# A change to a kernel

A Trainium2 kernel in Tile for eight cores. Each change is traced through the code before it is run; then its result is given, and at the end why.

## The inputs

From the reference program:

~~~python
kernel_name = 'mk_decoder_postln_d1_seqx_r2_44c2c3'
~~~

The reference program's inputs, by name, type and shape, before any split over the cores:

~~~text
x: bfloat16 [2, 1024, 512]
ctx_1024: bfloat16 [2, 2048, 512]
L0_attn_Wq: bfloat16 [512, 512]
L0_attn_bq: bfloat16 [512]
L0_attn_Wk: bfloat16 [512, 512]
L0_attn_bk: bfloat16 [512]
L0_attn_Wv: bfloat16 [512, 512]
L0_attn_bv: bfloat16 [512]
L0_attn_Wo: bfloat16 [512, 512]
L0_attn_bo: bfloat16 [512]
L0_xattn_wq: bfloat16 [512, 512]
L0_xattn_wk: bfloat16 [512, 512]
L0_xattn_wv: bfloat16 [512, 512]
L0_xattn_wo: bfloat16 [512, 512]
L0_xattn_bo: bfloat16 [512]
L0_ffn_router_w: bfloat16 [512, 8]
L0_ffn_router_b: bfloat16 [8]
L0_ffn_w1: bfloat16 [8, 512, 1024]
L0_ffn_b1: bfloat16 [8, 1024]
L0_ffn_w2: bfloat16 [8, 1024, 512]
L0_ffn_b2: bfloat16 [8, 512]
~~~

## The kernel

This version passes the check below. Parts that the changes do not touch are left out, as marked.

~~~python
from contextlib import ExitStack
import numpy as np
import functools
import itertools
import concourse.bass as bass
import concourse.tile as tile
from concourse import mybir
from concourse.libnrt import PhysicalAddress, get_dma_mask_from_physical, logical_to_physical_core_id
from concourse.kernels.custom_comms.operand import DstId, remote_transfer
BF = mybir.dt.bfloat16
F16 = mybir.dt.float16
F32 = mybir.dt.float32
# ... lines 13 to 15 left out
ACTF = mybir.ActivationFunctionType
AX = mybir.AxisListType
D = 512
H = 16
HD = 32
NE = 8
# ... lines 22 to 24 left out
CAP = 640.0
SCALE = HD ** -0.5
GROUPS = [list(range(8))]
W = 256
# ... lines 29 to 31 left out
def peers(slot):
    phys = [logical_to_physical_core_id(lg, slot, trn_type="TRN2") for lg in range(NODE)]
    table = {}
    for lg, ps in enumerate(phys):
        quad = [(1, phys[lg ^ 1], 0xFFFF), (2, phys[lg ^ 2], 0x00FF), (3, phys[lg ^ 3], 0xFF00)]
        for _, pd, m in quad:
            assert get_dma_mask_from_physical(ps, pd) & m == m
        p0 = phys[lg - lg % 8]
        free = get_dma_mask_from_physical(ps, p0)
        use = [e for e in range(16) if free >> e & 1][:8]
        assert len(use) == 8
        table[ps] = (lg % 8, tuple(quad), (p0, sum(1 << e for e in use)))
    return tuple(table[p] for p in range(NODE))
def arms(tc, engines):
    same = peers(0) == peers(1)
    for arm in tc.SwitchCoreId(engines, n=NODE if same else 4 * NODE):
        yield peers(arm.node_id_4 & 1)[arm.pa.phys]
def transfer(dst_phys, mask, sem, src, dst):
    pa = PhysicalAddress.from_phys(dst_phys)
    return remote_transfer(
        dst_ids=[DstId(rid=pa.rid, pnc=pa.pnc)], dma_engine_mask=mask, remote_sem=sem.sem, src=src, dst=dst
# ... lines 53 to 58 left out
def kernel(tc, ins, outs):
    nc = tc.nc
    PE, ACT, DVE, POOL, SP = nc.tensor, nc.scalar, nc.vector, nc.gpsimd, nc.sync
    EPE, EACT, EDVE, EPOOL = (
# ... lines 63 to 69 left out
    with es:
        const = es.enter_context(tc.sbuf_pool(name="const", bufs=1))
        ps_es = ExitStack()
        ps0_es = ExitStack()
        ps0 = ps0_es.enter_context(tc.psum_pool(name="ps0", bufs=8))
        def ps_m(dt=F32):
            n = 512 if dt == F32 else 1024
            return ps0.tile([128, n], dt, name="b", tag="b", bufs=8)
        persist = es.enter_context(tc.sbuf_pool(name="persist", bufs=1))
        work = es.enter_context(tc.sbuf_pool(name="work", bufs=2))
        rt = es.enter_context(tc.sbuf_pool(name="rt", bufs=1))
        attn_es = ExitStack()
        attn = attn_es.enter_context(tc.sbuf_pool(name="attn", bufs=1, side="right"))
        Ko = attn.tile([128, 4, 512], F16, name="Ko")
        Vo = attn.tile([128, 4, H, HD + 1], F16, name="Vo")
        Kr = attn.tile([128, 3, 4 * 512], F16, name="Kr")
        Vr = attn.tile([128, 3, 4 * H * (HD + 1)], F16, name="Vr")
        stage_es = ExitStack()
        stage = stage_es.enter_context(tc.sbuf_pool(name="stage", bufs=1))
        idb_d = nc.inline_tensor(np.eye(128, dtype=np.float32), name="c_eye")
        ident = stage.tile([128, 128], BF, name="ident")
        identh = const.tile([128, 128], F16, name="identh")
        identf = const.tile([128, 128], F32, name="identf")
        xn = stage.tile([128, 2, D], BF, name="xn")
        ones_w = stage.tile([128, D], BF, name="ones_w")
        brow2 = stage.tile([2, 2, D], BF, name="brow2")
        brow = stage.tile([1, 2, D], BF, name="brow")
# ... lines 97 to 99 left out
        ACT.dma_start(out=xn[:], in_=ins["x"][0].rearrange("(a p) c -> p a c", p=128))
        DVE.tensor_copy(ident[:], identf[:])
        DVE.tensor_copy(identh[:], identf[:])
        def load_w(name, eng):
            t = stage.tile([128, 4, D], BF, name="n_" + name, tag="nat", bufs=6)
# ... lines 105 to 111 left out
        load_row(brow[:, 0, :], "L0_attn_bv", ACT)
        ctxn = stage.tile([128, 4, D], BF, name="ctxn")
# ... lines 114 to 118 left out
        load_row(brow[:, 1, :], "L0_attn_bo", SP)
        wqn = load_w("L0_xattn_wq", SP)
        ones_b = const.tile([128, 128], BF, name="ones_b")
        ones_f = const.tile([1, 128], F32, name="ones_f")
        mone = const.tile([128, 1], F32, name="mone")
        DVE.memset(ones_b[:], 1.0)
        DVE.memset(mone[:], -1.0)
        POOL.memset(ones_f[:], 1.0)
        low_d = nc.inline_tensor(np.triu(np.ones((128, 128), np.float32), 1), name="c_low")
        low = const.tile([128, 128], BF, name="low")
        lowf = stage.tile([128, 128], F32, name="lowf")
# ... lines 130 to 133 left out
        iota = stage.tile([128, 512], F32, name="iota")
        iotah = const.tile([128, 512], F16, name="iotah")
        ltm_d = nc.inline_tensor(
            np.triu(np.ones((8, 8), np.float32), 1).T.copy().reshape(8, 8), name="c_ltm"
        )
        ltm = const.tile([1, 8], F32, name="ltm")
        woT = attn.tile([128, 4, D], BF, name="woT")
        call = rt.tile([1, 8, NE], F32, name="call")
        xbo = persist.tile([1, D], BF, name="xbo")
        rw = persist.tile([128, 4, NE], F32, name="rw")
        csn = persist.tile([128, NE], F32, name="csn")
        rbb = persist.tile([128, NE], F32, name="rbb")
        mhalf = persist.tile([128, 1], F32, name="mhalf")
        eps = persist.tile([128, 1], F32, name="eps")
        kint = persist.tile([1, 3], I32, name="kint")
        POOL.memset(mhalf[:], -0.5)
        POOL.memset(eps[:], 1e-5)
        for i, c in enumerate([1, W, 4]):
            POOL.memset(kint[:, i : i + 1], c)
        rwb = persist.tile([128, 4, NE], BF, name="rwb")
        rb = persist.tile([1, NE], BF, name="rb")
# ... lines 155 to 162 stand in the diff
            POOL.memset(qbd[:, i], 0.0)
        POOL.memset(Vo[:, :, :, HD : HD + 1], 1.0)
        flip = [0]
        def evac(o, i):
            flip[0] ^= 1
            if flip[0]:
                ACT.copy(o, i)
            else:
                DVE.tensor_copy(o, i)
        def split_tiles(name, tag):
            return [stage.tile([128, 2, D], BF, name=f"{name}{i}", tag=f"{tag}{i}") for i in range(2)]
        def transpose_w(wn, dst, on_act=(0, 1)):
            for h in range(2):
                pt = ps_m(BF)
# ... lines 177 to 182 left out
        def copy_by(on_act, o, i):
            if on_act:
                ACT.copy(o, i)
            else:
                DVE.tensor_copy(o, i)
        def ln_stats(src):
            st = work.tile([128, 6], F32, name="ln_st")
            mv = work.tile([128, 2], F32, name="ln_mv")
            rs = work.tile([128, 2], F32, name="ln_rs")
            DVE.bn_stats(st[:], src)
            DVE.bn_aggr(mv[:], st[:])
            POOL.tensor_tensor(rs[:, 0:1], mv[:, 1:2], eps[:], ALU.add)
            POOL.tensor_tensor(rs[:, 1:2], rs[:, 0:1], mhalf[:], ALU.pow)
            return mv, rs
        def ln_apply(eng, d, src, mv, rs):
            eng.tensor_scalar(d, src, mv[:, 0:1], rs[:, 1:2], ALU.subtract, ALU.mult)
        def send(cc, sem, src, dst, ds):
            for rank, qd, _ in arms(tc, [EPOOL]):
                cc.remote_dma_fused([transfer(pd, m, sem, src, dst[:, d - 1, :]) for d, pd, m in qd if d in ds])
            cc.wait_inc(sem, 16, acquire=[dst[:, d - 1, :] for d in ds])
        _, (k1, kW, k4) = nc.values_load_multi_w_load_instructions(
            kint[0:1, 0:3],
            engines=[EPE, EACT, EDVE],
            min_val=1,
            max_val=W,
# ... lines 208 to 210 left out
        manual.enter_context(tc.manual_schedule(engines={EPE, EACT, EDVE, EPOOL}))
        def warm(n):
            pw = ps_m()
            for i in range(n):
                PE.matmul(pw[:], lhsT=ones_w[:, 0:128], rhs=ones_w[:], start=(i == 0), stop=(i == n - 1))
# ... lines 216 to 218 left out
        xT = stage.tile([128, 4, 256], BF, name="xT")
        pt = ps_m(BF)
        v = pt[:].rearrange("p (k a c) -> p k a c", k=4, a=2)
        for k in range(4):
            for a in range(2):
                PE.transpose(v[:, k, a, :], xn[:, a, k * 128 : (k + 1) * 128], ident[:])
# ... lines 225 to 229 left out
        phik = stage.tile([128, 2, D], BF, name="phik")
        va1 = stage.tile([128, 2, H, HD + 1], BF, name="va1")
        POOL.memset(va1[:, :, :, HD : HD + 1], 1.0)
# ... lines 233 to 235 left out
        for a in range(2):
            pk = ps_m()
            PE.matmul(pk[:], lhsT=ones_b[0:2, :], rhs=brow2[:, 0, :], start=True, stop=False)
            for k in range(4):
                PE.matmul(pk[:], lhsT=xT[:, k, a * 128 : (a + 1) * 128], rhs=WkT[k // 2][:, k % 2, :], start=False, stop=(k == 3))
            ek = stage.tile([128, D], F32, name="ek", bufs=2)
            DVE.tensor_scalar_min(ek[:], pk[:], 1.0)
            ACT.activation(ek[:], ek[:], ACTF.Exp, bias=mone[:])
            eks.append((ek, pk))
        pv = []
        for a in range(2):
            pv.append(ps_m())
            PE.matmul(pv[a][:], lhsT=ones_b[0:1, :], rhs=brow[:, 0, :], start=True, stop=False)
# ... lines 249 to 251 left out
            ACT.copy(va1[:, a, :, 0:HD], pv[a][:].rearrange("p (h e) -> p h e", h=H))
        WqT = split_tiles("WqT", "wt0")
        transpose_w(Wqn, WqT)
        kvr = stage.tile([128, 3, 4 * (HD + 1)], F32, name="kvr")
        kvm = stage.tile([128, 4, HD + 1], F32, name="kvm")
        pkv = [ps_m() for _ in range(2)]
# ... lines 258 to 272 left out
        cc_es = es.enter_context(ExitStack())
        cc = cc_es.enter_context(
            tc.collective(replica_groups=GROUPS, shared_outs=[kvr[:], Kr[:], Vr[:], call[:]], sems=7)
        )
        send(cc, cc.sems[0], kvm[:].rearrange("p g e -> p (g e)"), kvr[:], [1])
        send(cc, cc.sems[1], kvm[:].rearrange("p g e -> p (g e)"), kvr[:], [2, 3])
# ... lines 279 to 284 left out
        phiq = [stage.tile([128, 2, 256], BF, name=f"phiq{i}") for i in range(2)]
        bd = stage.tile([128, 4, 132], BF, name="bd")
        POOL.memset(bd[:], 0.0)
        pqs, eqs = [], []
        for half in range(2):
# ... lines 290 to 296 left out
            eq = stage.tile([128, 512], F32, name="eq", bufs=2)
            DVE.tensor_scalar_min(eq[:], pq[:], 1.0)
            ACT.activation(eq[:], eq[:], ACTF.Exp, bias=mone[:])
            pqs.append(pq)
            eqs.append(eq)
# ... lines 302 to 305 left out
        def kproj(g):
# ... lines 307 to 309 left out
            ACT.copy(Ko[:, g, :], p[:])
        def vproj(a, ps_mm):
            p = ps_mm()
# ... lines 313 to 315 left out
        t0 = stage.tile([128, 4 * 33], F32, name="t0")
        t1 = stage.tile([128, 4, 33], F32, name="t1")
# ... lines 318 to 320 left out
            DVE.tensor_add(t0[:], kvr[:, 0, :], kvr[:, 1, :])
            DVE.tensor_add(t1f, t1f, t0[:])
            for j in range(4):
                r = slice(32 * j, 32 * j + 32)
                DVE.tensor_copy(bd[r, :, 33 * j : 33 * j + 33], t1[r, :, :])
        x1T = stage.tile([128, 4, 256], F16, name="x1T")
        def stage1(a, act, ps_mm):
            ts = slice(a * 128, (a + 1) * 128)
            pn = [ps_mm(), ps_mm()]
# ... lines 330 to 335 stand in the diff
            for b in range(2):
                DVE.tensor_scalar_max(dm[:, b], nd[b][:, :, :, 32], 1e-6)
            DVE.reciprocal(dm[:], dm[:])
            for b in range(2):
                DVE.tensor_mul(
                    at[:, 2 * b : 2 * b + 2], nd[b][:, :, :, 0:32], dm[:, b].unsqueeze(3).to_broadcast([128, 2, 4, 32])
                )
            yield
            pt = ps_mm(F16)
            for g in range(4):
                PE.transpose(pt[:, g * 128 : (g + 1) * 128], at[:, g].rearrange("p j e -> p (j e)"), identh[:])
# ... lines 347 to 367 stand in the diff
                for k in range(4):
                    PE.matmul(
                        pq[:, 0:128],
                        lhsT=wqT[k // 2][:, k % 2, g * 128 : (g + 1) * 128],
                        rhs=x1T[:, k, ts],
                        start=(k == 0),
                        stop=(k == 3),
                    )
# ... lines 376 to 381 stand in the diff
                v = pt[:].rearrange("p (k a c) -> p k a c", k=2, a=4)
                for k in range(2):
                    for a in range(4):
                        PE.transpose(v[:, k, a, :], won[:, a, (2 * half + k) * 128 : (2 * half + k + 1) * 128], ident[:])
                DVE.tensor_copy(woT[:, 2 * half : 2 * half + 2, :].rearrange("p k c -> p (k c)"), pt[:])
                yield
            pt = ps_mm(BF)
            PE.transpose(pt[:, 0:64], b1n[:], ident[0:64, 0:64])
            DVE.tensor_copy(b1f[:].rearrange("p e a -> p (e a)"), pt[:, 0:64])
            DVE.tensor_copy(low[:], lowf[:])
            DVE.tensor_copy(rw[:], rwb[:])
            yield
            pt = ps_mm()
# ... lines 395 to 403 stand in the diff
        transpose_w(Won, WoT, (1, 1))
        next(s0)
        kproj(0)
        next(s0)
        kproj(1)
        next(s0)
        transpose_w(wqn, wqT, (1, 1))
        kproj(2)
        kproj(3)
        Kof = Ko[:].rearrange("p g c -> p (g c)")
        send(cc, cc.sems[2], Kof, Kr[:], [1])
# ... lines 415 to 422 stand in the diff
        ACT.dma_start(out=iota[:], in_=iota_d[:, :])
        ACT.dma_start(out=rwb[:], in_=ins["L0_ffn_router_w"].rearrange("(a p) e -> p a e", p=128))
        ACT.dma_start(out=rb[:], in_=ins["L0_ffn_router_b"].rearrange("(a e) -> a e", a=1))
        ACT.dma_start(out=b1n[:], in_=ins["L0_ffn_b1"].rearrange("e (a p) -> (e a) p", p=128))
        ACT.dma_start(out=b2[:], in_=ins["L0_ffn_b2"][:, :])
        ACT.dma_start(out=ltm[:], in_=ltm_d[bass.ds(nc.scalar.partition_id(), 1), :])
        ps0_es.close()
        psum = ps_es.enter_context(tc.psum_pool(name="psum", bufs=2))
        def ps_s(dt=F32):
            return psum.tile([128, 1024], dt, name="s", tag="s", bufs=2)
        def ps_mm(dt=F32):
            n = 512 if dt == F32 else 1024
            return psum.tile([128, n], dt, name="mm", tag="mm", bufs=2)
        def ps_av():
            return psum.tile([128, 512], F32, name="av", tag="av", bufs=2)
# ... lines 438 to 444 left out
        def ktile(ct, g):
            s, c = ct // 4, ct % 4
            kk = Ko[:, g] if s == 0 else Krv[:, s - 1, g]
# ... lines 448 to 451 left out
        S, P, av = {}, {}, {}
        ofull = work.tile([128, 2, H, HD], F16, name="ofull", bufs=1)
        dens = work.tile([128, 2, H], F32, name="dens", bufs=1)
# ... lines 455 to 459 left out
        for u, (a, g, _) in enumerate(order):
            first.setdefault((a, g // 2), u)
            last[a, g // 2] = u
        def qk(u):
            a, g, cc_ = order[u]
            S[u] = ps_s()
            for c in range(2):
                PE.matmul(
                    S[u][:, c * 512 : (c + 1) * 512],
# ... lines 469 to 473 left out
            P[u] = work.tile([128, 2, 4, 128], BF, name="P", tag="P", bufs=3)
            ACT.activation(P[u][:].rearrange("p c j q -> p (c j q)"), S[u][:], ACTF.Exp, scale=SCALE)
        def pv_(u):
# ... lines 477 to 491 left out
            if u == last[key]:
                h0 = 8 * (g // 2)
                avv = t[:, 0:264].rearrange("p (h e) -> p h e", h=8)
                rc = work.tile([128, 8, 1], F32, name="rc")
                DVE.tensor_copy(dens[:, a, h0 : h0 + 8], avv[:, :, 32])
                DVE.reciprocal(rc[:], dens[:, a, h0 : h0 + 8].unsqueeze(2))
                DVE.tensor_mul(ofull[:, a, h0 : h0 + 8, :], avv[:, :, 0:32], rc[:].to_broadcast([128, 8, 32]))
        okn = rt.tile([1, 1], I32, name="okn")
        def check():
            lim = work.tile([128, 2, H], F32, name="lim", bufs=1)
            cnt = work.tile([128, 1], F32, name="cnt", bufs=1)
            cntb = work.tile([128, 1], BF, name="cntb", bufs=1)
            DVE.tensor_scalar(lim[:], dens[:], 1e-25, 1e30, ALU.max, ALU.min)
            DVE.scalar_tensor_tensor(lim[:], lim[:], 1.0, dens[:], ALU.mult, ALU.is_equal, accum_out=cnt[:])
            DVE.tensor_copy(cntb[:], cnt[:])
            pc = ps_s()
            PE.matmul(pc[0:1, 0:1], lhsT=cntb[:], rhs=ones_b[:, 0:1], start=True, stop=True)
            DVE.tensor_copy(okn[:], pc[0:1, 0:1])
        def exact(ai, gi, ji):
            h = gi * 4 + ji
            q = qbd[:].rearrange("p a g j q -> p (a g j q)")[:, bass.ds(ai * 2048 + h * 128, 128)]
            m = work.tile([128, 4], F32, name="xm", bufs=1)
            sc = []
            for i in range(2):
                sc.append(ps_s())
                for c in range(2):
                    slot = 2 * i + c
                    kk = Ko[:].rearrange("p g c -> p (g c)") if slot == 0 else Kr[:, slot - 1]
                    PE.matmul(sc[i][:, c * 512 : (c + 1) * 512], lhsT=q, rhs=kk[:, bass.ds(gi * 512, 512)], start=True, stop=True)
                DVE.reduce_max(m[:, i : i + 1], sc[i][:], axis=AX.X)
# ... lines 522 to 524 left out
            for i in range(2):
                pf = work.tile([128, 1024], F16, name="xP", tag="P", bufs=3)
                ACT.activation(pf[:], sc[i][:], ACTF.Exp, scale=SCALE, bias=m[:, 3:4])
                t = ps_mm(F16)
                for c in range(8):
                    PE.transpose(t[:, c * 128 : (c + 1) * 128], pf[:, c * 128 : (c + 1) * 128], identh[:])
                pt.append(work.tile([128, 1024], F16, name="xPT", tag="P", bufs=3))
                DVE.tensor_copy(pt[i][:], t[:])
            o = ps_av()
            for ct in range(16):
                s_, c = ct // 4, ct % 4
                v = Vo[:, c].rearrange("p h e -> p (h e)") if s_ == 0 else Vr[:, s_ - 1, c * 528 : (c + 1) * 528]
                PE.matmul(
                    o[:, 0:33],
                    lhsT=pt[ct // 8][:, (ct % 8) * 128 : (ct % 8 + 1) * 128],
                    rhs=v[:, bass.ds(h * 33, 33)],
                    start=(ct == 0),
                    stop=(ct == 15),
                )
            rc = work.tile([128, 1], F32, name="xrc", bufs=1)
            DVE.reciprocal(rc[:], o[:, 32:33])
            ofl = ofull[:].rearrange("p a h e -> p (a h e)")
            DVE.tensor_scalar_mul(ofl[:, bass.ds(ai * 512 + h * 32, 32)], o[:, 0:32], rc[:])
        mask = [rt.tile([128, NE], BF, name=f"mask{a}") for a in range(2)]
        m1 = [rt.tile([128, NE], F32, name=f"m1{a}") for a in range(2)]
        rank = [rt.tile([128, NE], F32, name=f"rank{a}") for a in range(2)]
# ... lines 551 to 614 stand in the diff
            DVE.scalar_tensor_tensor(t[:], E[:], 1.0, mask[a][:], ALU.mult, ALU.mult, accum_out=Z[:, 1:2])
            DVE.scalar_tensor_tensor(dd[:], Z[:, 0:1], 1e-9, Z[:, 1:2], ALU.mult, ALU.max)
            DVE.reciprocal(dd[:], dd[:])
            DVE.tensor_scalar_mul(wgt[a][:], t[:], dd[:])
        ncnt = rt.tile([1, NE], I32, name="ncnt")
# ... lines 620 to 628 stand in the diff
        qk(1)
        vproj(1, ps_mm)
        for u in range(64):
            if u + 2 < 64:
                qk(u + 2)
            if u == 0:
                vproj(2, ps_mm)
            if u == 1:
                vproj(3, ps_mm)
                send(cc, cc.sems[4], Vof, Vr[:], [1])
                send(cc, cc.sems[5], Vof, Vr[:], [2, 3])
# ... lines 640 to 646 stand in the diff
                for e in range(NE):
                    W1b[e] = late.tile([128, 4, F], BF, name=f"W1_{e}", tag=f"W1_{e}")
# ... lines 649 to 663 stand in the diff
            min_val=0,
            max_val=4096,
            skip_runtime_bounds_check_because="a sum of 4096 zeros and ones",
        )
        with tc.If(okv < OK_ALL):
            with tc.For_i(0, 2, 1) as ai:
                with tc.For_i(0, 4, 1) as gi:
                    with tc.For_i(0, 4, 1) as ji:
                        exact(ai, gi, ji)
# ... lines 673 to 678 stand in the diff
        moe_es = ExitStack()
        moe = moe_es.enter_context(tc.sbuf_pool(name="moe", bufs=1, side="right"))
        psum2 = es.enter_context(tc.psum_pool(name="psum2", bufs=2))
        def ps_h(dt=F32):
            n = 1024 if dt == F32 else 2048
            return psum2.tile([128, n], dt, name="h", tag="h", bufs=2)
        def ps_e(dt=F32):
            n = 1024 if dt == F32 else 2048
# ... lines 687 to 696 stand in the diff
            )
            for eng in (PE, ACT, DVE):
                for q in range(2):
                    eng.move_shape(
                        [eng.shape_register(4 * q + i) for i in range(4)],
                        [[(k1, ns[4 * q + i]), (k1, k1), (k1, k1), (k1, k1)] for i in range(4)],
                    )
            for q in range(2):
# ... lines 705 to 710 left out
            def onehot(e):
                Dm[e] = moe.tile([128, 2, W], BF, name="Dm", bufs=3)
                for a in range(2):
                    DVE.tensor_scalar(
                        sh(DVE, Dm[e][:, a, :], e), sh(DVE, iotah[:, 0:W], e), rm[a][:, e : e + 1], None, ALU.is_equal
                    )
            def dispatch(e):
                p = ps_e()
                for d in range(4):
                    for a in range(2):
                        PE.matmul(
                            sh(PE, p[:, d * W : (d + 1) * W], e),
                            lhsT=x2b[:, a, d * 128 : (d + 1) * 128],
                            rhs=sh(PE, Dm[e][:, a, :], e),
                            start=(a == 0),
                            stop=(a == 1),
                        )
                XT[e] = moe.tile([128, 4, W], BF, name="XT", bufs=3)
                DVE.tensor_copy(
                    sh(DVE, XT[e][:], 8 + e), sh(DVE, p[:].rearrange("p (d s) -> p d s", d=4), 8 + e)
                )
            def up(e):
                hT[e] = moe.tile([128, 8, W], BF, name="hT", bufs=2)
                for half in range(2):
                    p = ps_h()
                    for fl in range(4):
                        f = 4 * half + fl
                        for k in range(4):
                            PE.matmul(
                                sh(PE, p[:, fl * W : (fl + 1) * W], e),
# ... lines 741 to 745 left out
                    for fl in range(4):
                        f = 4 * half + fl
                        ACT.activation(
                            sh(ACT, hT[e][:, f, :], e),
                            sh(ACT, p[:, fl * W : (fl + 1) * W], e),
                            ACTF.Gelu,
                            bias=b1f[:, e, f : f + 1],
                        )
            def down(e):
                p = ps_e()
                for d in range(4):
                    for f in range(8):
                        PE.matmul(
                            sh(PE, p[:, d * W : (d + 1) * W], e),
                            lhsT=w2(e)[:, f, d * 128 : (d + 1) * 128],
                            rhs=sh(PE, hT[e][:, f, :], e),
                            start=(f == 0),
                            stop=(f == 7),
# ... lines 764 to 770 stand in the diff
                    PE.matmul(pc[0:NE, 0:1], lhsT=mask[a][:], rhs=ones_b[:, 0:1], start=(a == 0), stop=(a == 1))
                ncol = rt.tile([NE, 128], F32, name="ncol")
                DVE.tensor_copy(ncol[:], pc[0:NE, 0:1].to_broadcast([NE, 128]))
                PE.matmul(pc[:, 512 : 512 + NE], lhsT=ncol[:], rhs=lt8[:], start=True, stop=True)
                DVE.tensor_copy(off[:], pc[:, 512 : 512 + NE])
# ... lines 776 to 788 stand in the diff
            CT, wkT_ = {}, {}
            def bases():
                cm = rt.tile([1, NE], F32, name="cm")
                cw = rt.tile([1, 8, NE], F32, name="cw")
                DVE.tensor_mul(cw[:], call[:], ltm[:].unsqueeze(2).to_broadcast([1, 8, NE]))
                DVE.reduce_sum(cm[:], cw[:].rearrange("p r e -> p e r"), axis=AX.X)
                pb = ps_e()
                PE.matmul(pb[:, 0:NE], lhsT=ones_f[0:1, :], rhs=cm[:], start=True, stop=True)
                DVE.tensor_copy(base[:], pb[:, 0:NE])
            def prepare(a):
                gr = work.tile([128, NE], F32, name="gr")
                wk = work.tile([128, NE], F32, name="wk")
                wkb = work.tile([128, NE], F16, name="wkb")
# ... lines 802 to 817 stand in the diff
                DVE.tensor_scalar(c1[:], iotah[:], sc[:, 0:1], sc[:, 2:3], ALU.is_equal, ALU.mult)
                DVE.tensor_scalar(c2[:], iotah[:], sc[:, 1:2], sc[:, 3:4], ALU.is_equal, ALU.mult)
                DVE.tensor_add(cb[:], c1[:], c2[:])
                yield
                pt = ps_e(F16)
                for k in range(4):
                    PE.transpose(pt[:, k * 128 : (k + 1) * 128], cb[:, k * 128 : (k + 1) * 128], identh[:])
                PE.transpose(pt[0:NE, 1024:1152], wkb[:], identh[:])
                CT[a] = fin.tile([128, 512], F16, name="CT", bufs=2)
# ... lines 827 to 860 stand in the diff
            copy_by(st % 2, eoS[st][:], pt[:, 0:512])
# ... lines 862 to 881 stand in the diff
                for rk, _, (p0, m0) in arms(tc, [EPOOL, mybir.EngineType.SP]):
                    cc.remote_dma_fused([transfer(p0, m0, cc.sems[a], mine[a][:], every[a][:, rk, :])])
                    if rk == 0:
                        cc.wait_inc(cc.sems[a], 64, acquire=[every[a][:]])
                        SP.dma_start(out=of[a], in_=every[a][:])
~~~

## The check

Each version is built for the chip and then run in the instruction-level simulator with its race detector on. The run must end, and the outputs must be finite and agree with the reference within bounds. A version can fail by a data race, a semaphore race, a deadlock, NaN or inf, wrong values, a read of memory that it has not written, or a refusal by the build. The simulator fills memory that was never written with NaN and refuses most reads of bytes that still belong to an earlier tile. Tile gives a tile its slot at its first write; tiles of one tag take their slots in the order in which the code first writes them, while other ready work may be reordered; a deadlock over slots is found when the kernel is built.

## Change 1, to the kernel above

~~~diff
--- before.py
+++ after.py
@@ -155,8 +155,9 @@
         b1n = stage.tile([64, 128], BF, name="b1n")
         b1f = persist.tile([128, NE, 8], F32, name="b1f")
         b2 = persist.tile([NE, D], BF, name="b2")
-        x1 = attn.tile([128, 2, D], F32, name="x1")
-        x2 = persist.tile([128, 2, D], F32, name="x2")
+        x1h = attn.tile([128, 2, D], F16, name="x1h")
+        x1l = attn.tile([128, 2, D], F16, name="x1l")
+        x2l = persist.tile([128, 2, D], BF, name="x2l")
         x2b = persist.tile([128, 2, D], BF, name="x2b")
         qbd = attn.tile([128, 2, 4, 4, 128], F16, name="qbd")
         for i in range(2):
@@ -330,6 +331,9 @@
             for g in range(4):
                 o0 = (g % 2) * 132
                 PE.matmul(pn[g // 2][:, o0 : o0 + 132], lhsT=phiq[g // 2][:, g % 2, ts], rhs=bd[:, g, :], start=True, stop=True)
+            py = ps_mm()
+            PE.matmul(py[:], lhsT=ones_b[0:1, :], rhs=brow[:, 1, :], start=True, stop=False)
+            PE.matmul(py[:], lhsT=identh[:], rhs=xn[:, a, :], start=False, stop=False)
             at = stage.tile([128, 4, 4, 32], F16, name="at", bufs=2)
             dm = work.tile([128, 2, 2, 4], F32, name="dm")
             nd = [pn[b][:, 0:264].rearrange("p (g j e) -> p g j e", g=2, j=4) for b in range(2)]
@@ -347,21 +351,17 @@
             aT = stage.tile([128, 4, 128], F16, name="aT", bufs=2)
             DVE.tensor_copy(aT[:].rearrange("p g t -> p (g t)"), pt[:, 0:512])
             yield
-            py = ps_mm()
-            PE.matmul(py[:], lhsT=ones_b[0:1, :], rhs=brow[:, 1, :], start=True, stop=False)
             for g in range(4):
                 PE.matmul(py[:], lhsT=aT[:, g, :], rhs=WoT[g // 2][:, g % 2, :], start=False, stop=(g == 3))
-            y = work.tile([128, D], F32, name="y")
-            DVE.tensor_add(y[:], py[:], xn[:, a, :])
-            x1b = stage.tile([128, D], F16, name="x1b", bufs=2)
-            mv, rs = ln_stats(y[:])
-            ln_apply(DVE, x1b[:], y[:], mv, rs)
-            ln_apply(DVE, x1[:, a, :], y[:], mv, rs)
+            mv, rs = ln_stats(py[:])
+            ln_apply(DVE, x1h[:, a, :], py[:], mv, rs)
             yield
             pt = ps_mm(F16)
             for k in range(4):
-                PE.transpose(pt[:, k * 128 : (k + 1) * 128], x1b[:, k * 128 : (k + 1) * 128], identh[:])
+                PE.transpose(pt[:, k * 128 : (k + 1) * 128], x1h[:, a, k * 128 : (k + 1) * 128], identh[:])
             DVE.tensor_copy(x1T[:, :, ts], pt[:, 0:512].rearrange("p (k c) -> p k c", k=4))
+            x1f = stage.tile([128, D], F32, name="x1f", bufs=2)
+            ln_apply(DVE, x1f[:], py[:], mv, rs)
             for g in range(4):
                 yield
                 pq = ps_mm()
@@ -376,6 +376,8 @@
                 for j in range(4):
                     r = slice(32 * j, 32 * j + 32)
                     copy_by(act and g % 2, qbd[r, a, g, j, :], pq[r, 0:128])
+            yield
+            DVE.tensor_tensor(x1l[:, a, :], x1f[:], x1h[:, a, :], ALU.subtract)
         def late_consts():
             for half in range(2):
                 pt = ps_mm(BF)
@@ -395,9 +397,10 @@
             for k in range(4):
                 PE.matmul(pt[:, 0:NE], lhsT=ones_b[:], rhs=rwb[:, k, :], start=(k == 0), stop=(k == 3))
             PE.matmul(pt[:, NE : 2 * NE], lhsT=ones_b[0:1, :], rhs=rb[:], start=True, stop=True)
-            DVE.tensor_scalar_mul(csn[:], pt[:, 0:NE], -1.0)
+            DVE.tensor_scalar_mul(csn[:], pt[:, 0:NE], -1.0 / D)
+            DVE.tensor_tensor(rw[:], rw[:], csn[:].unsqueeze(1).to_broadcast([128, 4, NE]), ALU.add)
             DVE.tensor_copy(rbb[:], pt[:, NE : 2 * NE])
-            DVE.tensor_copy(iotah[:], iota[:])
+            DVE.tensor_scalar_add(iotah[:], iota[:], 1.0)
             DVE.tensor_copy(iota8[:], iota[:, 0:NE])
         s0 = stage1(0, True, ps_m)
         sum_kv()
@@ -415,8 +418,8 @@
         send(cc, cc.sems[3], Kof, Kr[:], [2, 3])
         next(s0)
         transpose_w(wvn, wvT, (1, 1))
-        for _ in s0:
-            pass
+        for _ in range(4):
+            next(s0)
         ACT.dma_start(out=xbo[:], in_=ins["L0_xattn_bo"].rearrange("(a c) -> a c", a=1))
         ACT.dma_start(out=lowf[:], in_=low_d[:, :])
         ACT.dma_start(out=lt8[:], in_=lt8_d[:, :])
@@ -551,64 +554,102 @@
         rm = [rt.tile([128, NE], F32, name=f"rm{a}") for a in range(2)]
         wgt = [rt.tile([128, NE], F32, name=f"wgt{a}") for a in range(2)]
         nrow = rt.tile([1, NE], F32, name="nrow")
-        def finish(a, act):
-            pt = ps_mm(F16)
+        lgs = [rt.tile([128, NE], F32, name=f"lg{a}") for a in range(2)]
+        mxs = [rt.tile([128, 8], F32, name=f"mx{a}") for a in range(2)]
+        Zs = [rt.tile([128, 2], F32, name=f"Z{a}") for a in range(2)]
+        def keep_warm(n):
+            pw = ps_s()
+            for i in range(n):
+                PE.matmul(pw[:, 0:512], lhsT=identh[:], rhs=Ko[:, 0], start=(i == 0), stop=(i == n - 1))
+        def finish(a, act, extra=None):
             ov = ofull[:, a].rearrange("p h e -> p (h e)")
-            for k in range(4):
-                PE.transpose(pt[:, k * 128 : (k + 1) * 128], ov[:, k * 128 : (k + 1) * 128], identh[:])
-            oT = work.tile([128, 512], F16, name="oT")
-            DVE.tensor_copy(oT[:], pt[:, 0:512])
+            oT = [work.tile([128, 256], F16, name=f"oT{i}", bufs=1) for i in range(2)]
+            def turn(i):
+                pt = ps_mm(F16)
+                for k in range(2):
+                    c = 2 * i + k
+                    PE.transpose(pt[:, k * 128 : (k + 1) * 128], ov[:, c * 128 : (c + 1) * 128], identh[:])
+                DVE.tensor_copy(oT[i][:], pt[:, 0:256])
+            def project(i):
+                for k in range(2):
+                    g = 2 * i + k
+                    PE.matmul(py[:], lhsT=oT[i][:, k * 128 : (k + 1) * 128], rhs=woT[:, g, :], start=False, stop=(g == 3))
+            turn(0)
             yield
             py = ps_mm()
-            for g in range(4):
-                PE.matmul(py[:], lhsT=oT[:, g * 128 : (g + 1) * 128], rhs=woT[:, g, :], start=(g == 0), stop=False)
-            PE.matmul(py[:], lhsT=ones_b[0:1, :], rhs=xbo[:], start=False, stop=True)
+            PE.matmul(py[:], lhsT=ones_b[0:1, :], rhs=xbo[:], start=True, stop=False)
+            PE.matmul(py[:], lhsT=identh[:], rhs=x1h[:, a, :], start=False, stop=False)
+            PE.matmul(py[:], lhsT=identh[:], rhs=x1l[:, a, :], start=False, stop=False)
+            project(0)
+            yield
+            turn(1)
+            if act:
+                keep_warm(1)
+            yield
+            project(1)
             y = work.tile([128, D], F32, name="y")
-            DVE.tensor_add(y[:], py[:], x1[:, a, :])
-            mv, rs = ln_stats(y[:])
-            ln_apply(DVE, x2b[:, a, :], y[:], mv, rs)
-            ln_apply(POOL, x2[:, a, :], y[:], mv, rs)
+            if act:
+                ACT.copy(y[:], py[:])
+                keep_warm(2)
+            mv, rs = ln_stats(py[:])
+            if not act:
+                DVE.tensor_copy(y[:], py[:])
+            if extra:
+                extra()
             yield
             pt = ps_mm()
             for k in range(4):
                 PE.transpose(pt[:, k * 128 : (k + 1) * 128], y[:, k * 128 : (k + 1) * 128], identf[:])
             yT = work.tile([128, 512], F32, name="yT", bufs=1)
             copy_by(act, yT[:], pt[:])
+            nb = work.tile([128, 1], F32, name="nb")
+            if act:
+                keep_warm(1)
+                DVE.scalar_tensor_tensor(nb[:], mv[:, 0:1], -1.0, rs[:, 1:2], ALU.mult, ALU.mult)
+                ACT.activation(x2b[:, a, :], py[:], ACTF.Identity, scale=rs[:, 1:2], bias=nb[:])
+            else:
+                ln_apply(DVE, x2b[:, a, :], y[:], mv, rs)
             yield
             pl = ps_mm()
             for k in range(4):
                 PE.matmul(pl[:, 0:NE], lhsT=yT[:, k * 128 : (k + 1) * 128], rhs=rw[:, k, :], start=(k == 0), stop=(k == 3))
-            lt = work.tile([128, NE], F32, name="lt")
-            lg = rt.tile([128, NE], F32, name=f"lg{a}")
-            mx = rt.tile([128, 8], F32, name=f"mx{a}")
+            lg, mx = lgs[a], mxs[a]
             ix = work.tile([128, 8], U32, name="ix")
             ixf = work.tile([128, 2], F32, name="ixf")
-            DVE.scalar_tensor_tensor(lt[:], csn[:], mv[:, 0:1], pl[:, 0:NE], ALU.mult, ALU.add)
-            DVE.scalar_tensor_tensor(lg[:], lt[:], rs[:, 1:2], rbb[:], ALU.mult, ALU.add)
+            DVE.scalar_tensor_tensor(lg[:], pl[:, 0:NE], rs[:, 1:2], rbb[:], ALU.mult, ALU.add)
             DVE.max(mx[:], lg[:])
             DVE.max_index(ix[:], mx[:], lg[:])
             DVE.tensor_copy(ixf[:], ix[:, 0:2])
             DVE.tensor_scalar(m1[a][:], iota8[:], ixf[:, 0:1], None, ALU.is_equal)
             DVE.scalar_tensor_tensor(mask[a][:], iota8[:], ixf[:, 1:2], m1[a][:], ALU.is_equal, ALU.add)
-            nm = work.tile([128, 1], F32, name="nm")
-            E = work.tile([128, NE], F32, name="E")
-            Z = rt.tile([128, 2], F32, name=f"Z{a}")
-            DVE.tensor_scalar_mul(nm[:], mx[:, 0:1], -1.0)
-            ACT.activation(E[:], lg[:], ACTF.Exp, bias=nm[:], accum_out=Z[:, 0:1])
+            x2f = work.tile([128, D], F32, name="x2f", bufs=1)
+            ln_apply(POOL, x2f[:], y[:], mv, rs)
+            POOL.tensor_tensor(x2l[:, a, :], x2f[:], x2b[:, a, :], ALU.subtract)
+            if act:
+                keep_warm(4)
             yield
             pr = ps_mm()
+            if a == 1:
+                pn = ps_mm()
+                for i in range(2):
+                    PE.matmul(pn[0:1, 0:NE], lhsT=ones_b[:, 0:1], rhs=mask[i][:], start=(i == 0), stop=(i == 1))
             PE.matmul(pr[:, 0:NE], lhsT=low[:], rhs=mask[a][:], start=True, stop=(a == 0))
             if a == 1:
                 PE.matmul(pr[:, 0:NE], lhsT=ones_b[:], rhs=mask[0][:], start=False, stop=True)
-                pn = ps_mm()
-                for i in range(2):
-                    PE.matmul(pn[0:1, 0:NE], lhsT=ones_b[:, 0:1], rhs=mask[i][:], start=(i == 0), stop=(i == 1))
                 DVE.tensor_scalar(ncnt[:], pn[0:1, 0:NE], 1.0, float(W), ALU.max, ALU.min)
+            DVE.scalar_tensor_tensor(rm[a][:], pr[:, 0:NE], 1.0, mask[a][:], ALU.add, ALU.mult)
+            if a == 1:
                 DVE.tensor_copy(nrow[:], pn[0:1, 0:NE])
-            DVE.tensor_copy(rank[a][:], pr[:, 0:NE])
-            t = work.tile([128, NE], F32, name="rmt")
-            DVE.scalar_tensor_tensor(t[:], rank[a][:], 1.0, mask[a][:], ALU.add, ALU.mult)
-            DVE.tensor_scalar_add(rm[a][:], t[:], -1.0)
+            DVE.tensor_scalar_add(rank[a][:], pr[:, 0:NE], 1.0)
+            if act:
+                keep_warm(2)
+            yield
+            lg, mx, Z = lgs[a], mxs[a], Zs[a]
+            nm = work.tile([128, 1], F32, name="nm")
+            E = work.tile([128, NE], F32, name="E")
+            Z = Zs[a]
+            DVE.tensor_scalar_mul(nm[:], mx[:, 0:1], -1.0)
+            ACT.activation(E[:], lg[:], ACTF.Exp, bias=nm[:], accum_out=Z[:, 0:1])
             yield
             dd = work.tile([128, 1], F32, name="dd")
             t = work.tile([128, NE], F32, name="wt")
@@ -620,9 +661,12 @@
         one = stage1(1, False, ps_mm)
         rest = late_consts()
         tail0 = finish(0, False)
-        plan = {u: one for u in (2, 3, 4, 8, 10, 11, 12, 13)}
-        plan.update({u: rest for u in (14, 15, 16, 17)})
-        plan.update({u: tail0 for u in (33, 35, 39, 41, 43, 45, 46)})
+        next(s0, None)
+        plan = {u: one for u in (2, 3, 4, 8, 10, 11, 12, 13, 14)}
+        plan.update({u: rest for u in (15, 16, 17, 18)})
+        plan.update({u: tail0 for u in (26, 28, 34, 36, 38, 40, 43, 45, 47)})
+        tail1 = finish(1, True, check)
+        plan.update({u: tail1 for u in (50, 52)})
         Vof = Vo[:].rearrange("p a h e -> p (a h e)")
         qk(0)
         vproj(0, ps_mm)
@@ -640,7 +684,7 @@
             pv_(u)
             if u in plan:
                 next(plan[u], None)
-            if u == 18:
+            if u == 19:
                 assert next(one, 0) == 0 and next(rest, 0) == 0
                 stage_es.close()
                 late = es.enter_context(tc.sbuf_pool(name="late", bufs=1, reuse_waits="tile"))
@@ -649,15 +693,9 @@
                     SP.dma_start(out=W1b[e][:], in_=ins["L0_ffn_w1"][e].rearrange("(k p) f -> p k f", p=128))
                     W2b[e] = late.tile([128, 8, D], BF, name=f"W2_{e}")
                     SP.dma_start(out=W2b[e][:], in_=ins["L0_ffn_w2"][e].rearrange("(k p) f -> p k f", p=128))
-        tail1 = finish(1, True)
-        next(tail1)
-        check()
         for _ in range(5):
-            next(tail1, None)
-        n = cc.remote_dma_broadcast_einops(call[:], nrow[:], remote_sem=cc.sems[6], repeat="R p f -> S p R f")
-        cc.wait_inc(cc.sems[6], n, acquire=[call[:]])
+            next(tail1)
         manual.close()
-        cc_es.close()
         _, (okv,) = nc.values_load_multi_w_load_instructions(
             okn[0:1, 0:1],
             engines=[EPE, EACT, EDVE, EPOOL, mybir.EngineType.SP],
@@ -673,6 +711,9 @@
             for a in range(2):
                 for _ in finish(a, True):
                     pass
+        n = cc.remote_dma_broadcast_einops(call[:], nrow[:], remote_sem=cc.sems[6], repeat="R p f -> S p R f")
+        cc.wait_inc(cc.sems[6], n, acquire=[call[:]])
+        cc_es.close()
         attn_es.close()
         ps_es.close()
         fin = es.enter_context(tc.sbuf_pool(name="fin", bufs=1, side="right"))
@@ -687,10 +728,14 @@
             return psum2.tile([128, n], dt, name="eo", tag="eo", bufs=2)
         eoP = fin.tile([128, 4, 512 + W], F16, name="eoP")
         eoW = [moe.tile([128, 4, W], F16, name=f"eoW{i}") for i in range(2)]
-        for w in eoW:
-            POOL.memset(w[:], 0.0)
         XT, hT, Dm = {}, {}, {}
-        with tc.manual_schedule(engines={EPE, EACT, EDVE}):
+        def onehot_all(e):
+            Dm[e] = moe.tile([128, 2, W], BF, name="Dm", bufs=3)
+            for a in range(2):
+                DVE.tensor_scalar(Dm[e][:, a, :], iotah[:, 0:W], rm[a][:, e : e + 1], None, ALU.is_equal)
+        with tc.manual_schedule(engines={EPE, EACT, EDVE, EPOOL}):
+            for i in range(2):
+                onehot_all(i)
             why = "a count of one-hot columns over 256 rows, clamped to 1..256"
             _, ns = nc.values_load_multi_w_load_instructions(
                 ncnt[0:1, 0:NE], engines=[EPE, EACT, EDVE], min_val=1, max_val=W, skip_runtime_bounds_check_because=why
@@ -764,7 +809,10 @@
                         )
                 w = eoW[e % 2]
                 DVE.tensor_copy(sh(DVE, w[:], 8 + e), sh(DVE, p[:].rearrange("p (d s) -> p d s", d=4), 8 + e))
-                DVE.tensor_copy(eoP[:, :, bass.ds(offs[e], W)], w[:])
+                if e == NE - 1:
+                    DVE.tensor_copy(eoP[:, :, bass.ds(offs[e], W)], w[:])
+                else:
+                    POOL.tensor_copy(eoP[:, :, bass.ds(poffs[e], W)], w[:])
             def offsets():
                 pc = ps_e()
                 for a in range(2):
@@ -776,13 +824,14 @@
                 DVE.tensor_copy(noff[:], off[0:1, :])
                 _, o = nc.values_load_multi_w_load_instructions(
                     noff[0:1, 0:NE],
-                    engines=[EDVE],
+                    engines=[EDVE, EPOOL],
                     min_val=0,
                     max_val=512,
                     skip_runtime_bounds_check_because="a prefix sum of counts that add up to 512",
                 )
                 offs.extend(o)
-            offs = []
+                poffs.extend(o)
+            offs, poffs = [], []
             off = rt.tile([128, NE], F32, name="off")
             noff = rt.tile([1, NE], I32, name="noff")
             base = rt.tile([128, NE], F32, name="base")
@@ -802,16 +851,17 @@
                 pos = work.tile([128, NE], F32, name="pos")
                 m2 = work.tile([128, NE], F32, name="m2")
                 sc = work.tile([128, 4], F32, name="sc")
-                tr = work.tile([128, NE], F32, name="tr")
+                tr = [work.tile([128, NE], F32, name=f"tr{i}") for i in range(4)]
                 DVE.tensor_tensor(gr[:], rank[a][:], base[:], ALU.add)
                 DVE.tensor_tensor(pos[:], rank[a][:], off[:], ALU.add)
                 DVE.tensor_tensor(m2[:], mask[a][:], m1[a][:], ALU.subtract)
-                DVE.scalar_tensor_tensor(wk[:], gr[:], CAP, wgt[a][:], ALU.is_lt, ALU.mult)
-                DVE.scalar_tensor_tensor(tr[:], m1[a][:], 1.0, pos[:], ALU.mult, ALU.mult, accum_out=sc[:, 0:1])
-                DVE.scalar_tensor_tensor(tr[:], m2[:], 1.0, pos[:], ALU.mult, ALU.mult, accum_out=sc[:, 1:2])
-                DVE.scalar_tensor_tensor(tr[:], m1[a][:], 1.0, wk[:], ALU.mult, ALU.mult, accum_out=sc[:, 2:3])
-                DVE.scalar_tensor_tensor(tr[:], m2[:], 1.0, wk[:], ALU.mult, ALU.mult, accum_out=sc[:, 3:4])
+                DVE.scalar_tensor_tensor(wk[:], gr[:], CAP + 1.0, wgt[a][:], ALU.is_lt, ALU.mult)
+                DVE.scalar_tensor_tensor(tr[0][:], m1[a][:], 1.0, pos[:], ALU.mult, ALU.mult, accum_out=sc[:, 0:1])
+                DVE.scalar_tensor_tensor(tr[1][:], m2[:], 1.0, pos[:], ALU.mult, ALU.mult, accum_out=sc[:, 1:2])
+                DVE.scalar_tensor_tensor(tr[2][:], m1[a][:], 1.0, wk[:], ALU.mult, ALU.mult, accum_out=sc[:, 2:3])
+                DVE.scalar_tensor_tensor(tr[3][:], m2[:], 1.0, wk[:], ALU.mult, ALU.mult, accum_out=sc[:, 3:4])
                 DVE.tensor_copy(wkb[:], wk[:])
+                yield
                 c1 = fin.tile([128, 512], F16, name="c1")
                 c2 = fin.tile([128, 512], F16, name="c2")
                 cb = fin.tile([128, 512], F16, name="cb")
@@ -827,34 +877,42 @@
                 wkT_[a] = fin.tile([NE, 128], F16, name="wkT_", bufs=2)
                 DVE.tensor_copy(CT[a][:], pt[:, 0:512])
                 DVE.tensor_copy(wkT_[a][:], pt[0:NE, 1024:1152])
-            onehot(0)
-            onehot(1)
             dispatch(0)
             next(tail1, None)
+            dispatch(1)
             onehot(2)
-            dispatch(1)
             up(0)
+            offsets()
+            for w in eoW:
+                POOL.memset(w[:], 0.0)
+            next(tail1, None)
             dispatch(2)
-            offsets()
             prep = [prepare(0), prepare(1)]
+            chunks = {2: [bases], 3: [lambda: next(prep[0])], 4: [lambda: next(prep[0])]}
+            chunks.update({5: [lambda: next(prep[1])], 6: [lambda: next(prep[1])]})
             for e in range(NE):
                 if e + 1 < NE:
                     up(e + 1)
                 if e + 3 < NE:
                     onehot(e + 3)
+                for f in chunks.get(e, []):
+                    f()
+                if e + 3 < NE:
                     dispatch(e + 3)
+                if e in (5, 7):
+                    next(prep[(e - 5) // 2], None)
                 down(e)
-                if e == 2:
-                    bases()
-                if e in (3, 4):
-                    next(prep[e - 3], None)
-                if e in (4, 5):
-                    next(prep[e - 4], None)
         every = [late.tile([128, 8, D], BF, name=f"every{a}", tag=f"W1_{a}") for a in range(2)]
         manual.enter_context(tc.manual_schedule(engines={EPE, EACT, EDVE, EPOOL}))
+        py = []
+        for a in range(2):
+            py.append(ps_h())
+            PE.matmul(py[a][:, 0:512], lhsT=identh[:], rhs=x2b[:, a, :], start=True, stop=False)
+            PE.matmul(py[a][:, 0:512], lhsT=identh[:], rhs=x2l[:, a, :], start=False, stop=False)
+            PE.matmul(py[a][:, 0:512], lhsT=wkT_[a][:], rhs=b2[:], start=False, stop=False)
         eoS = []
         for st in range(4):
-            pt = ps_h(F16)
+            pt = ps_e(F16)
             for d in range(4):
                 PE.transpose(pt[:, d * 128 : (d + 1) * 128], eoP[:, d, st * 128 : (st + 1) * 128], identh[:])
             eoS.append(fin.tile([128, D], F16, name=f"eoS{st}"))
@@ -862,20 +920,14 @@
         moe_es.close()
         of = out[:, :, :].rearrange("b (r a p) c -> a p (b r) c", r=4, a=2, p=128)
         mine = [fin.tile([128, D], BF, name=f"mine{a}") for a in range(2)]
-        ys, st = [], []
-        def residual(a):
-            py = ps_h()
+        st = []
+        for a in range(2):
             for k in range(4):
-                PE.matmul(py[:, 0:512], lhsT=CT[a][:, k * 128 : (k + 1) * 128], rhs=eoS[k][:], start=(k == 0), stop=False)
-            PE.matmul(py[:, 0:512], lhsT=wkT_[a][:], rhs=b2[:], start=False, stop=True)
-            ys.append(work.tile([128, D], F32, name="y"))
-            DVE.tensor_add(ys[a][:], py[:, 0:512], x2[:, a, :])
-        residual(0)
-        st.append(ln_stats(ys[0][:]))
-        residual(1)
-        ln_apply(DVE, mine[0][:], ys[0][:], *st[0])
-        st.append(ln_stats(ys[1][:]))
-        ln_apply(DVE, mine[1][:], ys[1][:], *st[1])
+                PE.matmul(py[a][:, 0:512], lhsT=CT[a][:, k * 128 : (k + 1) * 128], rhs=eoS[k][:], start=False, stop=(k == 3))
+        st.append(ln_stats(py[0][:, 0:512]))
+        st.append(ln_stats(py[1][:, 0:512]))
+        for a in range(2):
+            ln_apply(DVE, mine[a][:], py[a][:, 0:512], *st[a])
         manual.close()
         with tc.collective(replica_groups=GROUPS, shared_outs=[every[0][:], every[1][:]], sems=2) as cc:
             for a in range(2):
~~~

### Trace

1. Diff, in order.
- Consts: `x1` and `x2` (F32) become `x1h`, `x1l` (F16, attn) and `x2l` (BF, persist).
- `stage1`: `py` opens in the first segment and takes bias and `xn`; LN reads PSUM; `x1f` is new; one more yield.
- `late_consts`: `csn` is divided by D and added to `rw`; `iotah` is shifted by 1.
- `s0`: four nexts, a fifth later.
- `finish`: split into halves, with `keep_warm` on tag "s", residual through PE, `x2f`, `rm` and `rank` shifted.
- `plan` changes; `check` moves into `tail1`; the `call` broadcast and `cc_es.close()` move after the If.
- MoE: `onehot_all`; `eoP` written by POOL; memsets moved; `poffs`; `prepare` gains a yield; `py` on tag "h".

2. Space. Persist loses 2 KiB (4 to 2). In attn, 4 KiB becomes 2+2. Stage trades 2×1 KiB of `x1b` for 2×2 KiB of `x1f`. Work drops 1 KiB of `oT`, gains 2 KiB of `x2f` and small columns. In the late phase the printed left-side changes come to about −1 KiB, so no growth worth summing.

3. Generator counts. `stage1` yields after `at`, after `aT`, after `x1h`, four times in the g loop, and once before the subtract: 8 yields, 9 segments. For `s0`: three nexts, one, then `range(4)` makes 8, and `next(s0, None)` runs the subtract. That last one follows `ps0_es.close()` but reads only `x1f` and `x1h` in SBUF. For `one`, the plan has 2,3,4,8,10,11,12,13,14: nine entries. `rest` has 15 to 18 for four segments. The assert at `u == 19` therefore holds, and stage closes after `x1f`'s last read.

4. Do three live "mm" tiles in two slots deadlock `one` at u=2? PE order is pn[0], pn[1], then `py`'s first write. The third needs pn[0] released. Its readers are DVE's `tensor_scalar_max` and `tensor_mul(at[...], nd[b]...)`, which need only the pn matmuls. PE waits at `py`; DVE goes on; the b=0 multiply frees a slot. `pt` then takes pn[1]'s slot. No edge runs from the DVE reads back to `py`, so there is no cycle.

5. `py` then stays live to `ln_apply(DVE, x1f[:], py[:], mv, rs)`. The second `pt` must be written while `py` is held, and that last DVE read follows DVE's copy of `pt`. With strict rotation this would be a cycle, but slots come from a free pool: the first `pt` is freed by the `aT` copy, so the second lands there. With u=2,3,4,8 no other "mm" user falls between, since `vproj(2)` and `vproj(3)` are at u=0 and 1.

6. PSUM accumulation. `py` starts with the bias over all 512 columns, and later matmuls use `start=False`. Intervening transposes go to other tiles, each a full bank, so the Trainium skill's bank-wide clearing by a first matmul does not touch it. The operands `identh` F16 with `xn` BF mix 16-bit types, as `x1T` with `wqT` does.

7. `finish` segments: turn(0), project(0), turn(1), project(1), transposes, logits, ranks, E, weights: 8 yields, 9 segments. `tail0` has nine entries. `tail1` has 50 and 52, five nexts, then two in MoE: nine. If `order` finishes a=1's first eight heads at u=47 (lines left out), u=50 is late enough; likewise 26 and 34 against 23 and 31 for a=0.

8. Do ACT's `copy(y, py)` and DVE's `bn_stats` collide in one bank? The Trainium skill's PSUM page says even two reads collide, but Tile serialises same-bank accesses from two engines, and both are plain tracked accesses. The later `ACT.activation(x2b...)` depends on `nb`, after the DVE statistics.

9. `keep_warm` writes a "s" tile that nobody reads, releasable after the PE write. It is called only in act mode, in `tail1` after u=63 or in the fallback; neither holds both "s" slots. `check`'s `pc` is freed by the `okn` copy. `Ko` lives until `attn_es.close()`.

10. Algebra. Logits: y·(rw − sum/D) equals y·rw − mean·sum, so dropping the `csn` term is right. `nb` is −mean·rstd, matching Identity's scale·x + bias. `rm = (pr+1)*mask` against `iotah` 1..256 gives the same one-hot; unmasked 0 matches none. `rank` and `pos` carry +1, compared with `iotah` 1..512 (exact in F16), and the limit is `CAP + 1.0`. `iota8` copies the unshifted `iota`.

11. Broadcast. `nrow` is written in `tail1` segment seven and again in the fallback; the send now follows both. `call` is first read in `bases()` at e=2, after `wait_inc(... acquire=[call[:]])`. `cc_es.close()` still precedes `attn_es.close()`. The collective now spans the If and its loops; sems 0 to 5 have their waits in `send` on every core, and sem 6 is used after. No printed line forbids this.

12. MoE. `onehot_all(0)` and `(1)` write whole `Dm` tiles before dispatch; e=2 takes the third slot. POOL zeroes `eoW` before `down(0)`. `eoP` overlapping windows: POOL writes e=0..6 in code order and DVE's e=7 write to the same tile comes after them, all tracked dependencies. Both engines load `o`; SBUF only, legal for POOL. Final columns still reach 512.

13. `prepare`: bases at 2, prep0 at 3, 4, 5, prep1 at 5, 6, 7. `cb` has one slot: prep0's transposes are emitted at e=5, prep1's `cb` at e=6. `wgt[1]` comes from the last `tail1` next, before the loop.

14. End. Two `py` hold both "h" slots; transposes moved to "eo", two slots, each evacuated by `copy_by`. `x2l`, `wkT_` and `b2` are written earlier. Two live `ln_mv`/`ln_rs` fit bufs=2.

15. Nothing printed breaks. The riskiest access is `py`'s first write among two "mm" slots, closed by the DVE multiplies that free pn independently; next are the collective over the If and hidden `order`. The forecast is a pass.

Verdict before the run: it passes the check (chance of passing: 73 in 100).

### Result

The version passed the check.

## Why change 1 passed

A near version deadlocked:

~~~text
concourse.bass_interp.DeadlockException: Deadlock detected!
Tile E_5093 (needed by I-4924, BassTileConditionalBlock from kernel.py::703) is waiting for a slot of tag 'E' (without tag= or offset=, a tile's tag is its name) of pool 'work' (bufs=2); only 1 of that tag's slots is held (by E_4912), but this control-flow block can't start until as many are free as its body uses.
If the tiles on a line above must be live at the same time, raise bufs= for their tag or give some of them another tag.
Core 0, ins I-5194, InstRemoteDMABroadcastHostgenTriggerAnt from kernel.py::711 deadlocked waiting for instruction I-5178, InstTensorCopy from kernel.py::640 to complete in instruction I-5194
[cut]
~~~

From that version to this one:

~~~diff
--- before.py
+++ after.py
@@ -555,4 +555,7 @@
         wgt = [rt.tile([128, NE], F32, name=f"wgt{a}") for a in range(2)]
         nrow = rt.tile([1, NE], F32, name="nrow")
+        lgs = [rt.tile([128, NE], F32, name=f"lg{a}") for a in range(2)]
+        mxs = [rt.tile([128, 8], F32, name=f"mx{a}") for a in range(2)]
+        Zs = [rt.tile([128, 2], F32, name=f"Z{a}") for a in range(2)]
         def keep_warm(n):
             pw = ps_s()
@@ -611,6 +614,5 @@
             for k in range(4):
                 PE.matmul(pl[:, 0:NE], lhsT=yT[:, k * 128 : (k + 1) * 128], rhs=rw[:, k, :], start=(k == 0), stop=(k == 3))
-            lg = rt.tile([128, NE], F32, name=f"lg{a}")
-            mx = rt.tile([128, 8], F32, name=f"mx{a}")
+            lg, mx = lgs[a], mxs[a]
             ix = work.tile([128, 8], U32, name="ix")
             ixf = work.tile([128, 2], F32, name="ixf")
@@ -643,7 +645,8 @@
                 keep_warm(2)
             yield
+            lg, mx, Z = lgs[a], mxs[a], Zs[a]
             nm = work.tile([128, 1], F32, name="nm")
             E = work.tile([128, NE], F32, name="E")
-            Z = rt.tile([128, 2], F32, name=f"Z{a}")
+            Z = Zs[a]
             DVE.tensor_scalar_mul(nm[:], mx[:, 0:1], -1.0)
             ACT.activation(E[:], lg[:], ACTF.Exp, bias=nm[:], accum_out=Z[:, 0:1])
@@ -691,6 +694,6 @@
                     W2b[e] = late.tile([128, 8, D], BF, name=f"W2_{e}")
                     SP.dma_start(out=W2b[e][:], in_=ins["L0_ffn_w2"][e].rearrange("(k p) f -> p k f", p=128))
-        for _ in range(6):
-            next(tail1, None)
+        for _ in range(5):
+            next(tail1)
         manual.close()
         _, (okv,) = nc.values_load_multi_w_load_instructions(
~~~

The place that could most easily break is `tail1`, a generator suspended across `tc.If(okv < OK_ALL)`, whose body runs `finish(a, True)` for both halves with the same tags.

`finish` has 8 yields, so 9 segments. Here u=50 and 52 run two and `for _ in range(5)` runs segments 3 to 7, ending with `rank`. `E` is first written in segment 8, by the first `next(tail1, None)` in the MoE part, after the If, so no `E` slot is held when the block starts.

The near version ran six. `E` was then written before the If, while its reader, `DVE.scalar_tensor_tensor(t[:], E[:], ...)` in segment 9, came after it. The message names this: `E_4912` holds one of two slots, and the block "can't start until as many are free as its body uses". The body makes two `E` tiles. That rule comes from the message. The broadcast stuck on I-5178 follows, that copy being likely the fallback's `nrow`.

Stopping earlier leaves `lg` and `mx` to be read after the If. With per-call `rt` tiles (one slot per name) the body would likely have met the same block; not run. The hoisted `lgs` and `mxs` avoid it, and segment 8 reads what the fallback rewrote, if it ran. `Zs` is hoisted too, though `tail1` now writes and reads its `Z` only after the If.

On a chip. No chip run of this version is shown, and a pass in the simulator leaves that open.

The trace in hindsight. Step 7 came nearest: "`tail1` has 50 and 52, five nexts, then two in MoE: nine" is the right recount, but it was not used to ask which tiles stay live over the If. Step 11 noted that the collective spans the If and looked only at semaphores, `nrow`, `call` and the order of the closes; the slots of `E` and the later reads of `lg` and `mx` went unexamined, so the deciding risk was not closed.

Step 6 leaned on the unprinted `wqT` allocation, and step 7 on the left-out `order`. The pass settles, for the build and the simulator, the open doubts on mixed F16 and BF operands, on the two "mm" slots in steps 4 and 5, and on the collective spanning the If.

To carry over. When a generator is suspended across a Tile `If` whose body calls the same function, list the tiles written before the block and read after it, and check that each tag still has as many free slots as the body uses, unless the body uses the very same tile, as with the hoisted `lgs` and `mxs`.
